# A change to a kernel

A Trainium2 kernel in raw Bass. Each change is traced through the code before it is run; then its result is given, and at the end why.

## The kernel

This version passes the check below. Parts that the changes do not touch are left out, as marked.

~~~python
import math
from contextlib import ExitStack
import numpy as np
import concourse.bass as bass
from concourse import mybir
ds = bass.ds
class Tally:
    def __init__(self, sem):
        self.sem, self.base, self.k = sem, 0, 0
    def up(self, n=1):
        self.k += n
        return self.base + self.k
    def now(self):
        return self.base + self.k
    def enter(self, i, start, per):
        self.start, self.per, self.outer = start, per, self.base + self.k
        self.base, self.k = self.outer + (i - start) * per, 0
    def leave(self, trips):
        assert self.k == self.per, (self.k, self.per)
        self.base, self.k = self.outer + trips * self.per, 0
class Counts:
    def __init__(self, sems):
        self.t = {n: Tally(s) for n, s in sems.items()}
    def up(self, name, n=1):
        return self.t[name].up(n)
    def job(self, s):
        return s, self.t[f"slot{s}"].up()
    def enter(self, i, start, per):
        self.loop = per
        for n, k in per.items():
            self.t[n].enter(i, start, k)
    def leave(self, trips):
        for n in self.loop:
            self.t[n].leave(trips)
PLAN = [("score", 4), ("turn", 0), ("out", 1), ("turn", 1), ("relu", 2), ("score", 5), ("mix", 0),
# ... lines 36 to 41 left out
NO_JOB = ("mix", "relu", "relu next", "columns", "real imaginary", "magnitudes", "half phases",
          "every hidden")
BEFORE = ("hid", "emb", "col1", "qk", "v", "next", "relu next")
AFTER = (("out", 1), ("col2", 0), ("logit", 0))
FIRST = [("first", 0), ("first", 3), ("first", 2), ("first", 1), ("magnitudes", 2), ("emb", 0)]
START = [("columns", 3), ("half phases", 1), ("col1", 0), ("real imaginary", 3), ("qk", 0),
# ... lines 48 to 50 left out
END = [("out", 1), ("every hidden", 0), ("col2", 0), ("logit", 0)]
STEPS = [("residual", 1), ("second norm", 0), ("largest", 2), ("thresholds", 2), ("largest", 3), ("settle", 2),
         ("thresholds", 3), ("largest", 0), ("settle", 3), ("thresholds", 0),
         ("largest", 1), ("settle", 0), ("thresholds", 1), ("residual", 0), ("settle", 1), ("first norm", 0)]
STEPS_BEFORE = tuple((s, d) for s in ("largest", "thresholds", "settle") for d in (0, 1))
STEPS_AFTER = (("residual", 1), "second norm")
def steps(skip=()):
    return [(step, n) for step, n in STEPS
            if not (skip and (AFTER[0] in skip and (step in STEPS_AFTER or (step, n) in STEPS_AFTER)
                              or "next" in skip and (step, n) in STEPS_BEFORE
                              or "emb" in skip and step == "first norm"))]
# ... lines 62 to 75 left out
def per_round(rounds):
    n = {f"slot{s}": 0 for s in range(4)}
    at = 0
    for kind, k in PLAN:
        if kind not in NO_JOB:
            n[f"slot{at % 3}"] += rounds
            at += 1
        elif kind == "mix" and k % 4 == 0:
            n["slot3"] += rounds
    return n
def audio_tower(nc, x, tok_w1, tok_b1, tok_w2, tok_b2, w_qkv, w_out, b_out, w_r, e_w1, e_b1, e_w2, e_b2,
                cos_c, sin_c, out):
    f32, bf16, i32 = mybir.dt.float32, mybir.dt.bfloat16, mybir.dt.int32
    ALU, ACT, AX = mybir.AluOpType, mybir.ActivationFunctionType, mybir.AxisListType
    RMAX, RADD = bass.bass_isa.ReduceOp.max, bass.bass_isa.ReduceOp.add
    P = 128
    B, CH, T = x.shape
    PATCH = 200
    S = -(-T // PATCH)
    BINS = PATCH // 2 + 1
    HALF = PATCH // 2
    HID = tok_w1.shape[1]
    D = tok_w2.shape[1]
    MT = HID // P
    MR = HID - MT * P
    DH = 64
    HALVES = ((0, MR), (DH, DH + MR))
    ROWS = B * CH
    PARTS = ROWS * S // 1024
    NTOK = ROWS * S
    NT = NTOK // P
    G = NTOK // 512
    SEQ = NTOK // B
    HEADS = 8
    INNER = HEADS * DH
    E = w_r.shape[1]
    F = e_w1.shape[2]
    GE = E - 1
    CAP = min(1024, NTOK)
    CT = CAP // P
    EPS = 1e-5
    TINY = 1e-36
    SIGN, PI_BITS = -2147483648, 0x40490FDB
    LOWEST = -3.0e38
    rows2 = nc.dram_tensor("rows2", (NTOK, D), f32, kind="Internal").ap()
    plane = [nc.dram_tensor(f"plane{e}", (NTOK, D), f32, kind="Internal").ap() for e in range(GE)]
    ctx = ExitStack()
    with ctx:
        def sb(name, shape, dt=f32):
            return ctx.enter_context(nc.sbuf_tensor(name, shape, dt))
# ... lines 126 to 190 left out
        NS = 8
# ... lines 192 to 226 left out
        JB = 8
        BITS = 30
# ... lines 229 to 232 left out
        pr = cut([P, E, NT])
        seg32 = cut([P, E, NT])
        sel = cut([P, E, NT], bf16)
# ... lines 236 to 263 left out
        NZ = 2
        z = [cut([P, NT, D]) for i in range(NZ)]
        every_y = z[1]
        every_w = cut([P, NT])
# ... lines 268 to 288 left out
        ps = [ctx.enter_context(nc.psum_tensor(f"ps{i}", [P, 1024], f32)) for i in range(4)]
# ... lines 290 to 303 left out
        sems = {n: None if n.startswith("slot") and n[4:].isdigit() else ctx.enter_context(nc.semaphore(n))
                for n in names}
        block = ctx.enter_context(nc.Block())
        def layernorm(v, c, tiles, to, between):
# ... lines 308 to 313 left out
            v.drain()
            v.tensor_scalar(var_eps[:, :], mv[:, :, 1], EPS, None, ALU.add).then_inc(sems["ve_ok"], 1)
            between()
            v.wait_ge(sems["rstd_ok"], c.up("rstd_ok"))
# ... lines 318 to 322 left out
        def _(sp):
# ... lines 324 to 327 left out
            def part_in(i):
                sp.wait_ge(sems["fold_used"], i + 1)
                sp.dma_start(x_cur[:, :, 0:T], xr[i * (2 * P):(i + 1) * (2 * P), :].rearrange("(t p) n -> p t n", p=P))\
                    .then_inc(sems["x_in"], 16)
# ... lines 332 to 360 left out
            def rows_out(t):
                sp.wait_ge(sems["xn2_ok"], c.up("xn2_ok"))
                sp.dma_start(rows2[ds(t * 512, 512), :].rearrange("(j p) d -> p j d", p=P),
                             xn2[:, :, :]).then_inc(sems["rows_out"], 16)
# ... lines 365 to 376 left out
            def weights_in(e):
                p = e % 2
                sp.wait_ge(sems["ew_used"], e + 1)
                sp.dma_start(ew1[p][:, :], e_w1[e, :, :]).then_inc(sems[f"ew_in{p}"], 16)
                sp.dma_start(ew2[p][:, :, :], e_w2[e, :, :].rearrange("(k f) d -> f k d", f=P))\
                    .then_inc(sems[f"ew_in{p}"], 16)
                sp.dma_start(eb1[p][:, :], e_b1[e, :].rearrange("(k f) -> f k", f=P),
                             allow_slow_non_contiguous=True).then_inc(sems[f"ew_in{p}"], 16)
                sp.dma_start(eb2[p][:, :], e_b2[e, :].partition_broadcast(P)).then_inc(sems[f"ew_in{p}"], 16)
            def scattered(e):
                sp.wait_ge(sems[f"y_out{e % 2}"], (e // 2 + 1) * (16 * CT))
            for e in range(2):
                weights_in(e)
            for e in range(2, GE):
                weights_in(e)
            for e in range(GE - 2, GE):
                scattered(e)
                if e < GE - 1:
                    sp.dma_start(z[0][:, :, :], plane[e].rearrange("(p j) d -> p j d", p=P)).then_inc(sems["z_in0"], 16)
            last = plane[GE - 1].rearrange("(p j) d -> p j d", p=P)
            for q in range(4):
                rows = slice(q * NT // 4, (q + 1) * NT // 4)
# ... lines 399 to 405 left out
        def _(g):
# ... lines 407 to 424 left out
            g.engine_nop().then_inc(sems["const"], 1)
            def power():
                g.wait_ge(sems["ve_ok"], c.up("ve_ok"))
                g.tensor_tensor(rstd[:, :], var_eps[:, :], minus_half[:, :], ALU.pow)\
                    .then_inc(sems["rstd_ok"], 1)
            def anymore(d):
                g.wait_ge(sems["more_ok"], c.up("more_ok"))
                g.sem_inc(sems["pool_held"], 1)
                g.tensor_reduce(more_all[0:1, d, :], more[:, d, :], AX.C, ALU.max)\
                    .then_inc(sems["anymore_ok"], 1)
            def attention_round(skip=()):
                for step, n in steps(skip):
                    if step in ("first norm", "second norm"):
                        power()
                    elif step == "thresholds":
                        anymore(n)
            power()
            anymore(0)
            anymore(1)
            power()
            attention_round(AFTER)
            with g.Fori(0, G // 2 - 2) as r:
                c.enter(r, 0, {"ve_ok": 4, "more_ok": 8})
                for _ in range(2):
                    attention_round()
                c.leave(G // 2 - 2)
            attention_round()
            attention_round(("hid", "emb"))
            attention_round(BEFORE)
            power()
            g.wait_ge(sems["every_w_in"], 64)
            left = vb2
            for n in range(3):
                g.tensor_copy(vb2_part[n][:, :], left[:, :])
                g.drain()
                if n < 2:
                    g.tensor_tensor(vb2_left[:, :], left[:, :], vb2_part[n][:, :], ALU.subtract)
                    left = vb2_left
                    g.drain()
            g.tensor_tensor(vb2_sum[:, :], vb2_part[0][:, :], ident[0:3, 0:1].to_broadcast([3, D]), ALU.mult)
            for n in range(1, 3):
                g.tensor_tensor(vb2_part[n][:, :], vb2_part[n][:, :], ident[0:3, n:n + 1].to_broadcast([3, D]), ALU.mult)
                g.drain()
                g.tensor_tensor(vb2_sum[:, :], vb2_sum[:, :], vb2_part[n][:, :], ALU.add)
                g.drain()
            g.memset(vb2_one[:, :], 1.0)
            g.drain()
            g.engine_nop().then_inc(sems["b2_ok"], 1)
            g.wait_ge(sems["mx_in"], 1)
            g.partition_all_reduce(all_max[:, :], lg_max[:, :], P, RMAX).then_inc(sems["mx_ok"], 1)
            g.wait_ge(sems["sm_in"], 1)
            g.partition_all_reduce(all_sum[:, :], ex_sum[:, :], P, RADD).then_inc(sems["sm_ok"], 1)
            g.wait_ge(sems["ex_ok"], 1)
            g.tensor_copy(vals[:, :, :, 0], iota_r[:, 0:NT].unsqueeze(1).to_broadcast([P, E, NT]))
            g.tensor_copy(vals[:, :, :, 1], iota_p[:, :].unsqueeze(1).to_broadcast([P, E, NT]))
            g.wait_ge(sems["round_ok"], 1)
            g.tensor_tensor(rest[:, :, :], pr[:, :, :], vals[:, :, :, 2], ALU.subtract).then_inc(sems["rest_ok"], 1)
            g.wait_ge(sems["round_ok"], 2)
            g.tensor_tensor(vals[:, :, :, 4], rest[:, :, :], vals[:, :, :, 3], ALU.subtract)
            g.drain()
            g.engine_nop().then_inc(sems["vals_ok"], 1)
            g.wait_ge(sems["rows_out"], 16 * G + 1)
            def gather(e, p, half=range(CT)):
                g.wait_ge(sems["slots_ok"], e + 1)
                g.wait_ge(sems["xg_used"], e + 1)
                g.sem_inc(sems["pool_held"], 1)
                for s in half:
                    g.indirect_dma_start(xg[p][:, s, :], None, rows2[:, :],
                                         bass.IndirectOffsetOnAxis(ap=gather_at[p][:, s:s + 1], axis=0))\
                        .then_inc(sems[f"xg_in{p}"], 16)
            def scatter(e):
                p = e % 2
                g.wait_ge(sems["y_ok"], e * 2 + 1)
                g.sem_inc(sems["pool_held"], 1)
                for s in range(CT):
                    if s == CT // 2:
                        if e:
                            g.wait_ge(sems[f"y_out{1 - p}"], ((e - 1) // 2 + 1) * (16 * CT))
                            g.sem_inc(sems["y_free"], 1)
                        if 0 < e < GE - 1:
                            if e == 1:
                                g.wait_ge(sems["every_ok"], 1)
                                g.sem_inc(sems["pool_held"], 1)
                            else:
                                g.wait_ge(sems["acc"], (e - 1) * 16)
                                g.sem_inc(sems["pool_held"], 1)
                            g.dma_start(h[:, :, :].rearrange("p j d -> p (j d)"),
                                        plane[e - 1].rearrange("(p j) d -> p (j d)", p=P), accum_op=ALU.add,
                                        max_dma_last_dim=8192).then_inc(sems["acc"], 16)
                        g.wait_ge(sems["y_ok"], e * 2 + 2)
                        g.sem_inc(sems["pool_held"], 1)
                    g.indirect_dma_start(plane[e][:, :], bass.IndirectOffsetOnAxis(ap=add_at[p][:, s:s + 1], axis=0),
                                         y[p][:, s, :], None).then_inc(sems[f"y_out{p}"], 16)
            g.sem_inc(sems["y_free"], 2)
            for e in range(4):
                gather(e, e % 2)
            g.wait_ge(sems["planes_in"], 16 * (GE - 1))
            for e in range(GE - 4):
                scatter(e)
                gather(e + 4, e % 2)
            for e in range(GE - 4, GE):
                scatter(e)
            g.engine_nop().then_inc(sems["issued"], 1)
        @block.scalar
        def _(a):
            c = Counts(sems)
            a.dma_start(cosb[:, :], cos_c).then_inc(sems["basis_in"], 16)
            a.dma_start(sinb[:, :], sin_c).then_inc(sems["basis_in"], 16)
            def filled(job):
                a.wait_ge(sems[f"full{job[0]}"], job[1])
            def empty(job, dst, cols, func=ACT.Copy, **kw):
                filled(job)
                s = job[0]
                a.activation(dst, ps[s][:, 0:cols], func, **kw).then_inc(sems[f"free{s}"], 1)
            def every_gelu(i, part, job):
                filled(job)
                s = job[0]
                for q in range(2):
                    m = part * 2 + q
                    last = a.activation(vh[i % 2][:, m, :], ps[s][:, q * 512:(q + 1) * 512], ACT.Gelu,
                                        bias=vb1[:, m:m + 1])
                last.then_inc(sems[f"free{s}"], 1)
            def columns(i):
                for s, (k, dst) in enumerate(((BINS, even_t), (HALF - 1, odd_t))):
                    filled(c.job(s))
                    for t in range(2):
                        last = a.activation(
                            dst[:, t * 512:(t + 1) * 512].rearrange("k (r s) -> k s r", s=S),
                            ps[s][0:k, t * 512:(t + 1) * 512].rearrange("k (s r) -> k s r", s=S), ACT.Copy)
                    last.then_inc(sems[f"free{s}"], 1)
            def real_imaginary(i):
                if i > 1:
                    a.wait_ge(sems["ratio_ok"], i - 1)
                filled(c.job(2))
                a.activation(re[i % 2][:, :], ps[2][0:BINS, :], ACT.Copy)
                a.drain().then_inc(sems["re_ok"], 1)
                filled(c.job(3))
                a.activation(im[i % 2][:, :], ps[3][0:BINS, :], ACT.Identity, bias=zero[0:BINS, :])
                a.drain().then_inc(sems["im_ok"], 1)
                a.activation(re_sq[:, :], ps[2][0:BINS, :], ACT.Square).then_inc(sems["free2"], 1)
                a.activation(im_sq[:, :], ps[3][0:BINS, :], ACT.Square).then_inc(sems["free3"], 1)
                a.drain().then_inc(sems["sq_ok"], 1)
            def magnitudes(i):
                a.wait_ge(sems["msq_ok"], i + 1)
                a.activation(f_mag[:, i * 1024:(i + 1) * 1024], mag_sq[:, :], ACT.Sqrt).then_inc(sems["mag_ok"], 1)
            def half_phases(i):
                a.wait_ge(sems["ratio_ok"], i + 1)
                for t in (2 * i, 2 * i + 1):
                    a.activation(f_ang[:, t * 512:(t + 1) * 512], f_ang[:, t * 512:(t + 1) * 512], ACT.Arctan)\
                        .then_inc(sems["atan_ok"], 1)
            a.wait_ge(sems["zero_ok"], 1)
            columns(0)
            real_imaginary(0)
            columns(1)
            magnitudes(0)
            real_imaginary(1)
            columns(2)
            half_phases(0)
            magnitudes(1)
# ... lines 584 to 586 left out
            def attention_round(t, p, plan=PLAN, skip=()):
                for kind, n, job in walk(c, plan, skip):
                    if kind in ("first", "hid"):
                        filled(job)
                        for m in range(2 * n, min(2 * n + 2, MT)):
                            last = a.activation(hid[:, m, :], ps[job[0]][:, m % 2 * 512:(m % 2 + 1) * 512],
                                                ACT.Gelu, bias=b1c[:, m:m + 1])
                        if 2 * n == MT:
                            for r0, r1 in HALVES:
                                last = a.activation(hid_r[r0:r1, :], ps[job[0]][r0:r1, 0:256],
                                                    ACT.Gelu, bias=b1c[r0:r1, MT:MT + 1])
                        last.then_inc(sems[f"free{job[0]}"], 1)
                    elif kind == "emb":
                        filled(job)
                        a.activation(emb[:, :].rearrange("p (b n) -> p b n", b=2),
                                     ps[job[0]][:, :].rearrange("p (b n) -> p b n", b=2)[:, :, 0:2 * D], ACT.Copy)\
                            .then_inc(sems[f"free{job[0]}"], 1)
                    elif kind == "out":
                        empty(job, att[n][:, :], 2 * D)
                    elif kind == "logit":
                        filled(job)
                        a.activation(lg[:, :, ds((t - 1) * 4, 4)].rearrange("p e j -> p j e"),
                                     ps[job[0]][:, 0:4 * E].rearrange("p (j e) -> p j e", e=E), ACT.Copy)\
                            .then_inc(sems[f"free{job[0]}"], 1)
                    elif kind == "columns":
                        columns(n)
                    elif kind == "real imaginary":
                        real_imaginary(n)
                    elif kind == "magnitudes":
                        magnitudes(n)
                    elif kind == "half phases":
                        half_phases(n)
                    elif kind == "every hidden":
                        a.wait_ge(sems["every_w_in"], 64)
                        every_gelu(0, 0, job)
                    elif kind == "col1":
                        empty(job, xcur[:, :], 512)
                    elif kind == "col2":
                        empty(job, x2_all[:, ds((t - 1) * 512, 512)], 512)
                    elif kind == "qk":
                        empty(job, qk[1 - p][:, 2 * n:2 * n + 2, :].rearrange("p a n -> p (a n)"), 1024,
                              scale=DH ** -0.5 if n < 2 else 1.0)
                    elif kind == "v":
                        empty(job, v_sb[1 - p][:, 2 * n:2 * n + 2, :].rearrange("p a n -> p (a n)"), 1024)
                    elif kind in ("score", "next"):
                        empty(job, sc[n][:, :, :].rearrange("p a n -> p (a n)"), 1024)
                    elif kind in ("relu", "relu next"):
                        a.wait_ge(sems["tau_ok"], (t + 1 if kind == "relu next" else t) * 4 + (n // 2 + 1))
                        for r in range(4):
                            a.activation(prob[n % 2][:, r, :], sc[n][:, r, :], ACT.Relu,
                                         bias=minus_tau[:, n // 2, n % 2 * 4 + r:n % 2 * 4 + r + 1])
                        a.drain().then_inc(sems["relu_ok"], 1)
                    elif kind == "turn":
                        empty(job, prob_t[n % 2][:, :, :].rearrange("p a n -> p (a n)"), 1024)
                    elif kind == "mix" and n % 4 == 3:
                        empty(c.heads, o_t[:, :, :].rearrange("p a n -> p (a n)"), 1024)
            attention_round(-1, 1, FIRST)
# ... lines 644 to 654 left out
            a.wait_ge(sems["ex_in"], 1)
            a.activation(pr[:, :, :], lg[:, :, :], ACT.Exp).then_inc(sems["ex_ok"], 1)
            def halved(n, part, ok):
                a.wait_ge(sems[ok], 1)
                a.activation(half16[:, :, :], part[:, :, :], ACT.Copy)
                a.drain()
                a.activation(vals[:, :, :, 2 + n], half16[:, :, :], ACT.Copy)
                a.drain().then_inc(sems["round_ok"], 1)
            def every_out(i):
                empty(c.job(2), every_y[:, i * 4:(i + 1) * 4, :].rearrange("p j d -> p (j d)"), 512)
            halved(0, pr, "pr_ok")
            every_gelu(0, 1, c.job(3))
            every_gelu(1, 0, c.job(2))
            every_gelu(1, 1, c.job(1))
            every_out(0)
            every_gelu(2, 0, c.job(3))
            every_gelu(2, 1, c.job(1))
            halved(1, rest, "rest_ok")
            every_out(1)
            every_gelu(3, 0, c.job(3))
            every_gelu(3, 1, c.job(1))
            every_out(2)
            every_gelu(4, 0, c.job(3))
            every_gelu(4, 1, c.job(1))
            every_out(3)
            every_gelu(5, 0, c.job(3))
            every_gelu(5, 1, c.job(1))
            every_out(4)
            c.up("slot3", 1)
            every_gelu(6, 0, c.job(3))
            every_gelu(6, 1, c.job(1))
            every_out(5)
            a.drain().then_inc(sems["every_y_ok"], 1)
            c.up("slot0", BITS // 2 + 2)
            def expert_columns():
                empty(c.job(2), xg_t[:, :], 1024)
            def expert_gelus(n, p):
                a.wait_ge(sems[f"ew_in{p}"], (n + 1) * 64)
                for m in range(F // P):
                    empty(c.job(m % 2), eh[:, m, :], 1024, ACT.Gelu, bias=eb1[p][:, m:m + 1])
            expert_columns()
            expert_gelus(0, 0)
            expert_columns()
            c.up("slot3", 2)
            every_gelu(7, 0, c.job(3))
            every_gelu(7, 1, c.job(1))
            every_out(6)
            every_out(7)
            a.drain().then_inc(sems["every_y_ok"], 1)
            for e in range(1, GE):
                expert_gelus(e // 2, e % 2)
                if e + 1 < GE:
                    expert_columns()
        @block.tensor
        def _(t_):
            c = Counts(sems)
            mm = nc.tensor.matmul
            def slot(job):
                c.hidden.pop(job[0], None)
                t_.wait_ge(sems[f"free{job[0]}"], job[1])
                return ps[job[0]]
            def emptied(job):
                t_.wait_ge(sems[f"free{job[0]}"], job[1] + 1)
            def done(job, ins):
                ins.then_inc(sems[f"full{job[0]}"], 1)
            c.hidden = {}
            c.every = {}
            t_.sem_inc(sems["xg_used"], 2)
            t_.wait_ge(sems["const"], 1)
            def spectrum():
# ... lines 725 to 732 left out
                for s, basis, cols in ((2, cosb, even_t), (3, sinb, odd_t)):
# ... lines 734 to 738 left out
                    done(jobs[s], last)
            def every_hidden(i, part, job=None):
                job = job or c.job((2 if i == 1 else 3) if part == 0 else (1 if i else 3))
                c.every[i, part] = job
                o = slot(job)
                for q in range(2):
                    m = part * 2 + q
                    last = mm(o[:, q * 512:(q + 1) * 512], vw1[:, m * P:(m + 1) * P],
                              x2_all[:, i * 512:(i + 1) * 512], start=True, stop=True)
                done(job, last)
            def every_out(i, half):
                if half == 0:
                    if i == 0:
                        t_.wait_ge(sems["b2_ok"], 1)
                    for part in range(2):
                        emptied(c.every[i, part])
                    c.every_o = c.job(2)
                    slot(c.every_o)
                    mm(ps[2][:, 0:512].rearrange("p (j d) -> p j d", d=D), vb2_one[:, :],
                       vb2_sum[:, :].unsqueeze(1).to_broadcast([3, 4, D]), start=True, stop=False)
                for j in (0, 1) if half == 0 else (2, 3):
                    for k in range(F // P):
                        last = mm(ps[2][:, j * D:(j + 1) * D], vh[i % 2][:, k, j * P:(j + 1) * P], vw2[:, k, :],
                                  start=False, stop=(j == 3 and k == F // P - 1))
                if half == 1:
                    done(c.every_o, last)
# ... lines 765 to 904 left out
            def total(n, masks):
                job = c.job(0)
                o = slot(job)
                for k, mask in enumerate(masks):
                    t_.wait_ge(sems["cnt_in"], n + (k + 1))
                    rows = o[:, k * E * JB:(k + 1) * E * JB].rearrange("p (r j) -> p r j", j=JB)
                    for j in range(0, NT, JB):
                        last = mm(rows, ones[:, :], mask[:, :, j:j + JB], start=(j == 0), stop=(j + JB == NT))
                done(job, last)
# ... lines 914 to 944 left out
            def ranks(n, m):
                t_.wait_ge(sems["rk_in"], n + 1)
                job = c.job(0)
                o = slot(job)
                if m is eq:
                    rows = o[:, E * NT:E * (NT + JB)].rearrange("p (r j) -> p r j", j=JB)
                    for j in range(0, NT, JB):
                        mm(rows, ones[:, :], gt[:, :, j:j + JB], start=(j == 0), stop=(j + JB == NT))
                mm(o[:, 0:E * NT], not_before[:, :], m[:, :, :].rearrange("p e j -> p (e j)"), start=True, stop=True)
                done(job, mm(o[:, 512:512 + E * NT], ones[:, :], m[:, :, :].rearrange("p e j -> p (e j)"),
                             start=True, stop=True))
            ranks(0, eq)
            every_out(3, 1)
            ranks(1, sel)
            every_hidden(5, 0)
            every_hidden(5, 1)
            every_out(4, 0)
            def expert_slots(e, quarters=None):
                if quarters is None:
                    t_.wait_ge(sems["hot_ok"], e + 1)
                job = c.job(3)
                o = slot(job)
                for j in range(NT):
                    if quarters is not None and j % (NT // 4) == 0:
                        t_.wait_ge(sems["hot_quarter"], quarters + j // (NT // 4) + 1)
                    last = mm(o[:, 0:5 * CT], lo_hot[:, j, :], hi_val[:, j, :, :].rearrange("p v s -> p (v s)"),
                              start=(j == 0), stop=(j == NT - 1))
                done(job, last)
            def expert_columns(n, p):
                t_.wait_ge(sems[f"xg_in{p}"], (n + 1) * (16 * CT))
                job = c.job(2)
                o = slot(job)
                for s in range(CT):
                    last = nc.tensor.transpose(o[:, s * P:(s + 1) * P], xg[p][:, s, :], ident[:, :])
                done(job, last)
                return job
            def columns_used(job):
                emptied(job)
                t_.sem_inc(sems["xg_used"], 1)
            def expert_hidden(n, p, ahead=None):
                t_.wait_ge(sems[f"ew_in{p}"], (n + 1) * 64)
                jobs = []
                for m in range(F // P):
                    jobs.append(c.job(m % 2))
                    o = slot(jobs[-1])
                    for q in range(CAP // 512):
                        last = mm(o[:, q * 512:(q + 1) * 512], ew1[p][:, m * P:(m + 1) * P],
                                  xg_t[:, q * 512:(q + 1) * 512], start=True, stop=True)
                    done(jobs[-1], last)
                    if m == 1 and ahead is not None:
                        expert_slots(ahead)
                return jobs
            def expert_out(p, hidden):
                for job in hidden:
                    emptied(job)
                job = c.job(3)
                o = slot(job)
                for s in range(CT):
                    for k in range(F // P):
                        last = mm(o[:, s * D:(s + 1) * D], eh[:, k, s * P:(s + 1) * P], ew2[p][:, k, :],
                                  start=(k == 0), stop=(k == F // P - 1))
                    if s + 1 == CT // 2:
                        last.then_inc(sems["out_half"], 1)
                done(job, last)
            expert_slots(0, quarters=0)
            every_out(4, 1)
            every_hidden(6, 0)
            expert_slots(1, quarters=4)
            every_hidden(6, 1)
            every_out(5, 0)
            every_out(5, 1)
            columns_used(expert_columns(0, 0))
            hidden = expert_hidden(0, 0, 2)
            columns = expert_columns(0, 1)
            every_hidden(7, 0)
            every_hidden(7, 1)
            every_out(6, 0)
            expert_slots(3)
            every_out(6, 1)
            columns_used(columns)
            expert_out(0, hidden)
            every_out(7, 0)
            every_out(7, 1)
            for e in range(1, GE):
                hidden = expert_hidden(e // 2, e % 2)
                if e + 1 < GE:
                    columns = expert_columns((e + 1) // 2, (e + 1) % 2)
                    if e + 3 < GE:
                        expert_slots(e + 3)
                    columns_used(columns)
                expert_out(e % 2, hidden)
        @block.vector
        def _(v):
            c = Counts(sems)
            def filled(job):
                v.wait_ge(sems[f"full{job[0]}"], job[1])
                return ps[job[0]]
            def emptied(job):
                v.wait_ge(sems[f"free{job[0]}"], job[1] + 1)
            def free(job, ins):
                ins.then_inc(sems[f"free{job[0]}"], 1)
            v.sem_inc(sems["ew_used"], 2)
            v.wait_ge(sems["const"], 1)
            v.memset(x_cur[:, :, T:S * PATCH], 0.0)
# ... lines 1049 to 1052 left out
            def fold(i):
                xv = x_cur[:, :, :].rearrange("p t (s n) -> p (t s) n", n=PATCH)
                if i:
                    for s in range(2):
                        v.wait_ge(sems[f"full{s}"], i)
                v.wait_ge(sems["x_in"], (i + 1) * 16)
                v.tensor_copy(even[:, :, 0:BINS:HALF], xv[:, :, 0:BINS:HALF])
                v.tensor_tensor(even[:, :, 1:HALF], xv[:, :, 1:HALF], xv[:, :, PATCH - 1:HALF:-1], ALU.add)\
                    .then_inc(sems["fold"], 1)
                v.tensor_tensor(odd[:, :, :], xv[:, :, 1:HALF], xv[:, :, PATCH - 1:HALF:-1], ALU.subtract)\
                    .then_inc(sems["fold"], 1)
                v.drain().then_inc(sems["fold_used"], 1)
            def features(groups):
                for t in groups:
                    v.wait_ge(sems["atan_ok"], t + 1)
                    fa = f_ang[:, t * 512:(t + 1) * 512]
                    v.scalar_tensor_tensor(fa, fa, 2.0, f_cor[t // 2][:, t % 2 * 512:(t % 2 + 1) * 512],
                                           ALU.mult, ALU.add).then_inc(sems["feat_ok"], 1)
            def squares(i):
                r, m = re[i % 2], im[i % 2]
# ... lines 1073 to 1076 left out
                v.wait_ge(sems["re_ok"], i + 1)
                v.scalar_tensor_tensor(f_cor[i], r[:, :], 0.0, pi_im[:, :], ALU.is_lt, ALU.mult)
                v.wait_ge(sems["sq_ok"], i + 1)
                if i:
# ... lines 1081 to 1083 left out
            def ratios(i):
                part = slice(i * 1024, (i + 1) * 1024)
                r, m = re[i % 2], im[i % 2]
                v.wait_ge(sems["mag_ok"], i + 1)
                v.scalar_tensor_tensor(den[:, :].bitcast(i32), r[:, :].bitcast(i32), SIGN,
                                       f_mag[:, part].bitcast(i32), ALU.bitwise_and, ALU.bitwise_or)
                v.drain()
                v.tensor_tensor(den[:, :], den[:, :], r[:, :], ALU.add)
                v.drain()
                v.reciprocal(den[:, :], den[:, :])
                v.drain()
                v.tensor_tensor(f_ang[:, part], m[:, :], den[:, :], ALU.mult).then_inc(sems["ratio_ok"], 1)
            def largest(d, jobs, heads=(0, 1)):
                for u in heads:
                    emptied(jobs[u])
                v.sem_inc(sems["held"], 1)
                if 0 in heads:
                    v.drain()
                for r in range(4 * heads[0], 4 * heads[-1] + 4):
                    v.max(top[d % 2][:, r, 0:8], sc[2 * d + r // 4][:, r % 4, :])
# ... lines 1104 to 1132 left out
                v.sem_inc(sems["held"], 1)
# ... lines 1134 to 1185 left out
            def go_on():
                return v.value_load(go[0:1, 0:1], min_val=0, max_val=1) > 0
            def rest_of_refinement(d):
                newton(d)
                with v.If(go_on()):
                    newton(d)
                    with v.If(go_on()):
                        with v.Fori(0, 24):
                            with v.If(go_on()):
                                newton(d)
                            v.drain()
                        v.drain()
                v.drain()
            settled = Tally(None)
            def settle(d, more_follow):
                v.wait_ge(sems["anymore_ok"], c.up("anymore_ok"))
                v.sem_inc(sems["held"], 1)
# ... lines 1203 to 1214 left out
                nc.switch_bb(f"settled{n}")
                v.tensor_scalar(minus_tau[:, d, :], tau[:, d, :], -1.0, None, ALU.mult).then_inc(sems["tau_ok"], 1)
            def attention_round(t, skip=(), last=False):
                jobs = {(k, n): job for k, n, job in walk(c, PLAN, skip)}
                mine = steps(skip)
                closing = [n for step, n in mine if step == "settle"][-1]
                if not ahead:
                    ahead.append(v.mark_branch_hint_location())
                def pair(n):
                    kind, u = ("next", 2 * n) if n < 2 else ("score", 2 * n)
                    return [jobs[kind, u], jobs[kind, u + 1]]
                begun = None
                for (step, n), (following, after) in zip(mine, mine[1:] + [(None, None)]):
                    if step == "largest":
                        largest(n, pair(n), (1,) if n == begun else (0, 1))
                    elif step == "thresholds" and following == "largest":
                        begun = after
                        laced_thresholds(n, after, pair(after)[0])
                    elif step == "thresholds":
                        thresholds(n)
                    elif step == "settle":
                        settle(n, n != closing or not last)
                    elif step == "residual":
                        residual(jobs["out", n], t - n, n)
                    elif step == "second norm":
                        begun = 2
                        second_norm(t - 1, lambda: largest(2, pair(2), (0,)))
                    elif step == "first norm":
                        first_norm(jobs["emb", 1], t + 2)
            def residual(job, t, b):
                emptied(job)
                tiles = h[:, ds(t * 4 + 2 * b, 2), :]
                v.tensor_tensor(tiles, tiles, att[b][:, :].rearrange("p (j d) -> p j d", d=D), ALU.add)
            def first_norm(job, t):
                tiles = emb[:, :].rearrange("p (j d) -> p j d", d=D)
                emptied(job)
                v.sem_inc(sems["held"], 1)
                def kept():
                    v.tensor_tensor(h[:, ds(t * 4, 4), :], tiles, bob[:, :].unsqueeze(1).to_broadcast([P, 4, D]), ALU.add)
                layernorm(v, c, tiles, xn, kept).then_inc(sems["xn_ok"], 1)
            def second_norm(t, between):
                v.wait_ge(sems["rows_out"], t * 16 + 1)
                v.sem_inc(sems["held"], 1)
                layernorm(v, c, h[:, ds(t * 4, 4), :], xn2, between).then_inc(sems["xn2_ok"], 1)
# ... lines 1259 to 1316 left out
            v.drain()
            v.tensor_scalar(var_eps[:, :], mv[:, :, 1], EPS, None, ALU.add).then_inc(sems["ve_ok"], 1)
            v.wait_ge(sems["rows_out"], (G - 1) * 16 + 1)
            v.sem_inc(sems["held"], 1)
# ... lines 1321 to 1332 left out
            def over_tokens(m):
                return m[:, :].unsqueeze(2).to_broadcast([P, E, NT])
            def flat(m):
                return m[:, :, :].rearrange("p e j -> p (e j)")
# ... lines 1337 to 1340 left out
            v.wait_ge(sems["ex_ok"], 1)
            v.tensor_reduce(ex_sum[:, :], pr[:, :, :], AX.X, ALU.add).then_inc(sems["sm_in"], 1)
            v.wait_ge(sems["sm_ok"], 1)
            v.reciprocal(all_sum[:, :], all_sum[:, :])
            v.drain()
            v.tensor_tensor(pr[:, :, :], pr[:, :, :], over_tokens(all_sum), ALU.mult).then_inc(sems["pr_ok"], 1)
            def add_up(counts, rows):
                v.tensor_reduce(counts, ps[0][:, 0:rows * JB].rearrange("p (r j) -> p r j", j=JB), AX.X, ALU.add)\
                    .then_inc(sems["free0"], 1)
# ... lines 1350 to 1379 left out
            def ranks(mask):
                v.drain().then_inc(sems["rk_in"], 1)
                filled(c.job(0))
                if mask is eq:
                    v.tensor_reduce(above_thr[:, :], ps[0][:, E * NT:E * (NT + JB)].rearrange("p (r j) -> p r j", j=JB),
                                    AX.X, ALU.add)
                v.tensor_tensor_scan(flat(rank), flat(seg32), ps[0][:, 512:512 + E * NT], 0.0, ALU.mult, ALU.add)
                v.drain()
                if mask is eq:
                    v.tensor_scalar(wanted[:, :], above_thr[:, :], -1.0, float(CAP), ALU.mult, ALU.add)
                v.tensor_tensor(flat(rank), flat(rank), ps[0][:, 0:E * NT], ALU.add).then_inc(sems["free0"], 1)
                v.drain()
# ... lines 1392 to 1407 left out
            v.sem_inc(sems["held"], 1)
            def compared(j0, j1):
                for j in range(j0, j1):
                    v.tensor_scalar(lo_hot[:, j, :], iota_b[:, :], lo_e[:, j:j + 1], None, ALU.is_equal)
            def one_hots(e, first=False, quarters=False):
                v.tensor_copy(lo_e[:, :], lo_f[:, ds(e, 1), :].rearrange("p e j -> p (e j)"))
                v.drain()
                hi = hi_f[:, ds(e, 1), :].rearrange("p e j -> p (e j)")
                va = vals[:, ds(e, 1), :, :].rearrange("p e j n -> p (e j) n")
                if not first and not quarters:
                    compared(0, NT)
                v.tensor_tensor(hi_hot[:, :, :], iota_r[:, 1:CT + 1].unsqueeze(1).to_broadcast([P, NT, CT]),
                                hi.unsqueeze(2).to_broadcast([P, NT, CT]), ALU.is_equal)
                v.drain()
                v.tensor_tensor(hi_val[:, :, :, :], hi_hot[:, :, :].unsqueeze(2).to_broadcast([P, NT, 5, CT]),
                                va.unsqueeze(3).to_broadcast([P, NT, 5, CT]), ALU.mult)
                for q in range(4 if quarters else 0):
                    compared(q * NT // 4, (q + 1) * NT // 4)
                    v.drain().then_inc(sems["hot_quarter"], 1)
                for q in range(4 if first else 0):
                    rows = slice(q * NT // 4, (q + 1) * NT // 4)
                    v.tensor_tensor(lo_hot[:, rows, :], iota_b[:, :].unsqueeze(1).to_broadcast([P, NT // 4, P]),
                                    lo_e[:, rows].unsqueeze(2).to_broadcast([P, NT // 4, P]), ALU.is_equal)
                    v.drain().then_inc(sems["hot_quarter"], 1)
                v.drain().then_inc(sems["hot_ok"], 1)
            def slots(n, p, first=False):
                e = n * 2 + p
                job = c.job(3)
                free(job, v.tensor_copy(parts[:, :, :].rearrange("p v s -> p (v s)"), filled(job)[:, 0:5 * CT]))
                v.drain()
                if not first:
                    v.wait_ge(sems[f"xg_in{p}"], n * (16 * CT))
                v.scalar_tensor_tensor(gather_at[p][:, :], parts[:, 0, :], float(P), parts[:, 1, :], ALU.mult, ALU.add)
                v.drain().then_inc(sems["slots_ok"], 1)
                v.tensor_tensor(parts[:, 2, :], parts[:, 2, :], parts[:, 3, :], ALU.add)
                v.scalar_tensor_tensor(slot_i[:, ds(e, 1), :].rearrange("p e s -> p (e s)"), parts[:, 1, :], float(NT),
                                       parts[:, 0, :], ALU.mult, ALU.add)
                v.drain()
                v.tensor_tensor(slot_w[:, ds(e, 1), :].rearrange("p e s -> p (e s)"), parts[:, 2, :], parts[:, 4, :],
                                ALU.add)
                v.drain()
            def weighted(n, p):
                e = n * 2 + p
                v.wait_ge(sems[f"ew_in{p}"], (n + 1) * 64)
                v.wait_ge(sems["y_free"], e + 1)
                job = c.job(3)
                v.tensor_copy(add_at[p][:, :], slot_i[:, ds(e, 1), :].rearrange("p e s -> p (e s)"))
                w = slot_w[:, ds(e, 1), :].rearrange("p e s -> p (e s)")
                v.wait_ge(sems[f"ew_in{p}"], (n + 1) * 64)
                for half in range(2):
                    if half == 0:
                        v.wait_ge(sems["out_half"], e + 1)
                        v.sem_inc(sems["held"], 1)
                    else:
                        filled(job)
                        v.sem_inc(sems["held"], 1)
                    s0, s1 = half * CT // 2, (half + 1) * CT // 2
                    o3 = ps[3][:, s0 * D:s1 * D].rearrange("p (s d) -> p s d", d=D)
                    v.tensor_tensor(o3, o3, eb2[p][:, :].unsqueeze(1).to_broadcast([P, CT // 2, D]), ALU.add)
                    v.drain()
                    weigh = v.tensor_tensor(y[p][:, s0:s1, :], o3,
                                            w[:, s0:s1].unsqueeze(2).to_broadcast([P, CT // 2, D]), ALU.mult)
                    if half == 1:
                        free(job, weigh)
                        v.sem_inc(sems["ew_used"], 1)
                    v.drain().then_inc(sems["y_ok"], 1)
            def every_added(groups):
                for j in range(groups.start * 4, groups.stop * 4):
                    v.scalar_tensor_tensor(h[:, j, :], every_y[:, j, :], every_w[:, j:j + 1], h[:, j, :],
                                           ALU.mult, ALU.add)
            c.up("slot3", 5)
            one_hots(0, first=True)
            slots(0, 0, first=True)
            c.up("slot3", 1)
            one_hots(1, quarters=True)
            slots(0, 1, first=True)
            one_hots(2)
            slots(1, 0)
            c.up("slot3", 1)
            one_hots(3)
            slots(1, 1)
            v.tensor_tensor(every_w[:, :], pr[:, E - 1, :], sel[:, E - 1, :], ALU.mult)
            v.wait_ge(sems["every_y_ok"], 1)
            v.drain()
            every_added(range(0, 6))
            weighted(0, 0)
            v.wait_ge(sems["every_y_ok"], 2)
            v.sem_inc(sems["held"], 1)
            every_added(range(6, 8))
            v.drain().then_inc(sems["every_ok"], 1)
            for e in range(4, GE):
                one_hots(e)
                slots(e // 2, e % 2)
                weighted((e - 3) // 2, (e - 3) % 2)
            for e in range(GE - 3, GE):
                weighted(e // 2, e % 2)
            v.wait_ge(sems["issued"], 1)
            v.sem_inc(sems["held"], 1)
            v.wait_ge(sems["acc"], 16 * (GE - 2))
            v.sem_inc(sems["held"], 1)
            v.wait_ge(sems["z_in0"], 16)
            v.sem_inc(sems["held"], 1)
            v.tensor_tensor(h[:, :, :], h[:, :, :], z[0][:, :, :], ALU.add).then_inc(sems["z_used"], 1)
            v.drain()
            for q in range(4):
                rows = slice(q * NT // 4, (q + 1) * NT // 4)
                v.wait_ge(sems[f"zq_in{q}"], 16)
                v.sem_inc(sems["held"], 1)
                v.tensor_tensor(h[:, rows, :], h[:, rows, :], z[1][:, rows, :], ALU.add)\
                    .then_inc(sems["z_used"], 1)
_INS = ['x', 'L0_tok_w1', 'L0_tok_b1', 'L0_tok_w2', 'L0_tok_b2', 'L0_attn_W_qkv', 'L0_attn_W_out', 'L0_attn_b_out',
        'L0_ffn_Wr', 'L0_ffn_W1', 'L0_ffn_b1', 'L0_ffn_W2', 'L0_ffn_b2']
_OUT = ((16, 256, 128), 'float32')
def spectrum_bases(patch=200):
    k, n = np.arange(patch // 2 + 1), np.arange(patch // 2 + 1)
    angle = 2.0 * np.pi * ((n[:, None] * k[None, :]) % patch) / patch
    cosines, sines = np.cos(angle), -np.sin(angle)
    sines[:, 0] = 0.0
    sines[:, -1] = 0.0
    return cosines.astype(np.float32), sines[1:-1].astype(np.float32)
def build(nc, shapes):
    args = [nc.dram_tensor(f"in_{n}_dram", shape, dt, kind="ExternalInput").ap() for n, shape, dt in shapes]
    cosines, sines = spectrum_bases()
    cos_c = nc.dram_tensor("cosines", cosines.shape, mybir.dt.float32, kind="ExternalInput").ap()
    sin_c = nc.dram_tensor("sines", sines.shape, mybir.dt.float32, kind="ExternalInput").ap()
    out = nc.dram_tensor("out_0_dram", _OUT[0], mybir.dt.float32, kind="ExternalOutput").ap()
    audio_tower(nc, *args, cos_c, sin_c, out)
# ... lines 1535 to 1550 left out
~~~

## The check

Each version is built for the chip and then run in the instruction-level simulator with its race detector on. The run must end, and the outputs must be finite and agree with the reference within bounds. A version can fail by a data race, a semaphore race, a deadlock, NaN or inf, wrong values, a read of memory that it has not written, or a refusal by the build. The simulator fills memory that was never written with NaN and refuses most reads of bytes that still belong to an earlier tile.

## Change 1, to the kernel above

~~~diff
--- before.py
+++ after.py
@@ -451,7 +451,6 @@
             attention_round()
             attention_round(("hid", "emb"))
             attention_round(BEFORE)
-            power()
             g.wait_ge(sems["every_w_in"], 64)
             left = vb2
             for n in range(3):
@@ -470,6 +469,7 @@
             g.memset(vb2_one[:, :], 1.0)
             g.drain()
             g.engine_nop().then_inc(sems["b2_ok"], 1)
+            power()
             g.wait_ge(sems["mx_in"], 1)
             g.partition_all_reduce(all_max[:, :], lg_max[:, :], P, RMAX).then_inc(sems["mx_ok"], 1)
             g.wait_ge(sems["sm_in"], 1)
@@ -492,6 +492,7 @@
                     g.indirect_dma_start(xg[p][:, s, :], None, rows2[:, :],
                                          bass.IndirectOffsetOnAxis(ap=gather_at[p][:, s:s + 1], axis=0))\
                         .then_inc(sems[f"xg_in{p}"], 16)
+                    g.drain()
             def scatter(e):
                 p = e % 2
                 g.wait_ge(sems["y_ok"], e * 2 + 1)
@@ -515,6 +516,7 @@
                         g.sem_inc(sems["pool_held"], 1)
                     g.indirect_dma_start(plane[e][:, :], bass.IndirectOffsetOnAxis(ap=add_at[p][:, s:s + 1], axis=0),
                                          y[p][:, s, :], None).then_inc(sems[f"y_out{p}"], 16)
+                    g.drain()
             g.sem_inc(sems["y_free"], 2)
             for e in range(4):
                 gather(e, e % 2)
@@ -677,6 +679,7 @@
             every_gelu(4, 0, c.job(3))
             every_gelu(4, 1, c.job(1))
             every_out(3)
+            a.drain().then_inc(sems["every_y_ok"], 1)
             every_gelu(5, 0, c.job(3))
             every_gelu(5, 1, c.job(1))
             every_out(4)
@@ -981,7 +984,7 @@
             def columns_used(job):
                 emptied(job)
                 t_.sem_inc(sems["xg_used"], 1)
-            def expert_hidden(n, p, ahead=None):
+            def expert_hidden(n, p, ahead=None, behind=1):
                 t_.wait_ge(sems[f"ew_in{p}"], (n + 1) * 64)
                 jobs = []
                 for m in range(F // P):
@@ -991,7 +994,7 @@
                         last = mm(o[:, q * 512:(q + 1) * 512], ew1[p][:, m * P:(m + 1) * P],
                                   xg_t[:, q * 512:(q + 1) * 512], start=True, stop=True)
                     done(jobs[-1], last)
-                    if m == 1 and ahead is not None:
+                    if m == behind and ahead is not None:
                         expert_slots(ahead)
                 return jobs
             def expert_out(p, hidden):
@@ -1014,7 +1017,7 @@
             every_out(5, 0)
             every_out(5, 1)
             columns_used(expert_columns(0, 0))
-            hidden = expert_hidden(0, 0, 2)
+            hidden = expert_hidden(0, 0, 2, behind=0)
             columns = expert_columns(0, 1)
             every_hidden(7, 0)
             every_hidden(7, 1)
@@ -1026,12 +1029,9 @@
             every_out(7, 0)
             every_out(7, 1)
             for e in range(1, GE):
-                hidden = expert_hidden(e // 2, e % 2)
+                hidden = expert_hidden(e // 2, e % 2, e + 3 if e + 3 < GE else None)
                 if e + 1 < GE:
-                    columns = expert_columns((e + 1) // 2, (e + 1) % 2)
-                    if e + 3 < GE:
-                        expert_slots(e + 3)
-                    columns_used(columns)
+                    columns_used(expert_columns((e + 1) // 2, (e + 1) % 2))
                 expert_out(e % 2, hidden)
         @block.vector
         def _(v):
@@ -1481,25 +1481,28 @@
             c.up("slot3", 1)
             one_hots(1, quarters=True)
             slots(0, 1, first=True)
+            v.tensor_tensor(every_w[:, :], pr[:, E - 1, :], sel[:, E - 1, :], ALU.mult)
             one_hots(2)
+            v.wait_ge(sems["every_y_ok"], 1)
+            v.sem_inc(sems["held"], 1)
+            every_added(range(0, 4))
             slots(1, 0)
             c.up("slot3", 1)
             one_hots(3)
-            slots(1, 1)
-            v.tensor_tensor(every_w[:, :], pr[:, E - 1, :], sel[:, E - 1, :], ALU.mult)
-            v.wait_ge(sems["every_y_ok"], 1)
-            v.drain()
-            every_added(range(0, 6))
-            weighted(0, 0)
             v.wait_ge(sems["every_y_ok"], 2)
             v.sem_inc(sems["held"], 1)
-            every_added(range(6, 8))
-            v.drain().then_inc(sems["every_ok"], 1)
+            every_added(range(4, 6))
+            slots(1, 1)
             for e in range(4, GE):
                 one_hots(e)
+                weighted((e - 4) // 2, (e - 4) % 2)
                 slots(e // 2, e % 2)
-                weighted((e - 3) // 2, (e - 3) % 2)
-            for e in range(GE - 3, GE):
+                if e == 4:
+                    v.wait_ge(sems["every_y_ok"], 3)
+                    v.sem_inc(sems["held"], 1)
+                    every_added(range(6, 8))
+                    v.drain().then_inc(sems["every_ok"], 1)
+            for e in range(GE - 4, GE):
                 weighted(e // 2, e % 2)
             v.wait_ge(sems["issued"], 1)
             v.sem_inc(sems["held"], 1)
~~~

### Trace

1. The diff, in order.
 - GpSimd: the last `power()` (waits `ve_ok`, reads `var_eps`, writes `rstd`, increments `rstd_ok`) moves below the `vb2_*` arithmetic and the `b2_ok` increment.
 - GpSimd: `g.drain()` after each indirect DMA in `gather` (`xg`, `xg_in`) and `scatter` (`plane`, `y_out`).
 - Scalar: a further `every_y_ok` increment after `every_out(3)`.
 - Tensor: `expert_hidden` gets `behind`. Job S2 moves to after m=0, and S(e+3) moves from after `expert_columns` to after m=1 of `expert_hidden(e)`. `columns_used` follows its transposes at once.
 - Vector: `every_w` is written earlier. `every_added` is split 0-4, 4-6, 6-8 behind `every_y_ok` 1, 2, 3. `weighted(e-4)` stands between `one_hots(e)` and `slots(e)`. `every_ok` moves into trip e=4, and the tail has four `weighted` calls.

2. Do the engines still count PSUM slot 3 alike? S is `expert_slots`, H is `every_hidden`, O is `expert_out`. Tensor: S0, H(6,0), S1, S2, H(7,0), S3, O0, then trip e=1 gives S4, O1; e=2 gives S5, O2. The last trip with `e + 3 < GE` is e=GE-4: S(GE-1), O(GE-4), followed by O(GE-3), O(GE-2), O(GE-1). Vector: S0, up 1, S1, S2, up 1, S3, then e=4 gives O0, S4; e=5 gives O1, S5; e=GE-1 gives O(GE-5), S(GE-1); the tail gives O(GE-4) to O(GE-1). The lists agree. Scalar's `c.up` calls and jobs are unaltered. S2 at m=0 uses slot 3 while the hidden jobs use 0 and 1, so those orders also stand.

3. Can `one_hots` overwrite `lo_hot` or `hi_val` under TensorE? `one_hots(3)` follows `slots(1, 0)`, whose `filled(job)` waits for S2. `one_hots(4)` follows `slots(1, 1)`, waiting for S3. In a middle trip, `one_hots(e)` follows `slots(e-1)`. S(e-1) has completed each time.

4. Does the wait for `every_y_ok` 1 before `slots(1, 0)` form a cycle? Scalar reaches that increment after `every_out(3)`, which Tensor issues before `expert_slots(0)`. It needs nothing from S2. Value 2 comes after `every_out(5)`; Tensor issues `every_out(5, 1)` after S1, which `slots(0, 1)` has already consumed. `one_hots(2)` and `one_hots(3)` stand before those two waits, so TensorE's `hot_ok` 3 and 4 are also supplied.

5. Value 3 needs `every_out(7)`. Tensor issues it after O0, and O0 needs slot 3 freed by `slots(1, 1)`, which is before the wait. In trip 4, S4 needs `hot_ok` 5 from `one_hots(4)` and slot 3 from `weighted(0, 0)`; both precede `slots(2, 0)`. Scalar reaches `expert_gelus(0, 1)` after `every_out(7)`, with no return dependency on Vector's `every_ok`. No cycle.

6. Is enough data ready for each split? `every_out(i)` writes columns 4i to 4i+3. After `every_out(3)` columns 0-15 are written and `every_added(range(0, 4))` reads exactly those; value 2 covers 16-23 and value 3 covers 24-31. Each increment rides on `a.drain()`. All come from Scalar in order, so no other increment can satisfy the wrong wait.

7. `every_w` is written, then `one_hots(2)` drains several times before `every_added` reads it. Its inputs `pr` and `sel` were already normalised and selected before the ranks of `sel`. The placement of `every_w` is by `cut`, whose base is partly left out; an alias cannot be judged.

8. Can `every_ok` hang GpSimd? `scatter(1)` first needs `y_ok` 3, from `weighted(0, 1)` in trip 5. `every_ok` was raised in trip 4. The accumulating DMA on `h` therefore starts after all additions and their drain. This requires GE at least 5. E is not printed; with GE 4 the loop would be empty. `CAP = min(1024, NTOK)` with 4096 output tokens suggests more experts, but this is not proof.

9. The lag of four: `weighted(k)` needs `y_free` k+1. The start gives 2, `scatter(k-1)` brings it to k+1. Before it comes `gather(k+2)`, needing `slots_ok` k+3 (`slots(k+2)`, two trips earlier than `weighted(k)`) and `xg_used` k+3 (2 plus columns 0 to k, the last used in Tensor trip k-1, before O(k)). For k=2: 3, given by `scatter(1)` before its wait on `every_ok`. For k=GE-1: `scatter(GE-2)` supplies GE. `y[p]` and `add_at[p]` are free by then, since the `y_out` wait precedes the `y_free` increment.

10. Weights: `expert_hidden(e)` needs `weights_in(e)`, hence `ew_used` e+1, hence `weighted(e-2)`. Vector does this in trip e+2, after `slots(e+1)`. S(e+1) is in Tensor trip e-2, and O(e-2) in that trip too. Both are earlier than Tensor trip e. S(e+3) inside trip e needs only O(e-1) freed and `one_hots(e+3)`. For e=1 this was step 5. The order has no loop.

11. `gather(e)` reuse: `slots(4)` waits `xg_in0` for 2·16·CT, from gathers 0 and 2. Gather 2 needs `slots_ok` 3 and `xg_used` 3; `slots(1, 0)` and columns 0 provide them. `gather(4)` follows `scatter(0)`, whose `y_ok` 1 and 2 come from `weighted(0, 0)` before `slots(4)`. Columns 4 in trip 3 get it. `xg_t` is rewritten by Scalar only after all gelus of the preceding expert, so its readers have finished.

12. The added drains act on the Pool engine between DMA issues. `xg_in` and `y_out` remain the completion semaphores, so they remove no data dependency; they need no peer.

13. Moved `power()`: Vector now waits for `rstd_ok` until the `vb2` arithmetic ends, which needs `every_w_in` 64. Would SP load those weights only after the last `rows_out`, which waits on `xn2_ok`? That would hang. The loads are in left-out lines. Printed evidence: Scalar's `END` puts "every hidden", with its `every_w_in` wait, between `out` and `col2`, filling the norm's gap; this suggests early loads but does not prove it. The count in `power()` stays the same.

14. The move also lets `vb2_part`, `vb2_left` and `vb2_sum` be written before `ve_ok`. They are written after `every_w_in` only. Their buffers are declared in left-out lines, so an overlap with attention buffers is not shown. `b2_ok` now rises earlier, after its drain, so the reader in `every_out(0, 0)` is still covered.

15. Weighing: every printed chain closes. The riskiest new access is the early `every_added` into `h`, closed against the accumulating DMA by `g.wait_ge(sems["every_ok"], 1)`; the riskiest new wait is the last `power()` behind `every_w_in`, which the printed lines do not contradict. The remaining doubt is over hidden placement or load order. A pass is forecast.

Verdict before the run: it passes the check (chance of passing: 77 in 100).

### Result

The version passed the check. It also gave the right result on a Trainium2 chip.

## Why change 1 passed

A near version deadlocked:

~~~text
DeadlockException: Deadlock detected!
simulate(): machine quiescent with 41 timeline(s) still parked — deadlock:
  Core 0: DVE waits for PL, PL waits for DVE.
  The program has branches, so an instruction said to be still to come may never run.
  Core 0: DVE is stuck at I-12749 (TensorCopy
~~~

From that version to this one:

~~~diff
--- before.py
+++ after.py
@@ -1503,5 +1503,5 @@
                     every_added(range(6, 8))
                     v.drain().then_inc(sems["every_ok"], 1)
-            for e in range(GE - 3, GE):
+            for e in range(GE - 4, GE):
                 weighted(e // 2, e % 2)
             v.wait_ge(sems["issued"], 1)
~~~

The change makes `weighted` lag four experts behind `one_hots`. The loop `for e in range(4, GE)` now calls `weighted((e - 4) // 2, (e - 4) % 2)`, which covers experts 0 to GE-5. `for e in range(GE - 4, GE)` must supply the last four, GE-4 to GE-1.

The near version starts its tail at GE-3, so expert GE-4 is never weighted. After expert GE-5, `y_ok` stands at 2(GE-4), while `scatter(GE-4)` waits for `e * 2 + 1`, that is 2(GE-4)+1. Pool parks there. `weighted` of GE-3 waits for `y_free` GE-2, which only the middle of `scatter(GE-4)` would give, since `y_free` starts at 2 and each scatter from 1 on adds one. Its `ew_in` wait is not the obstacle: `ew_used` has reached GE-2, which `weights_in(GE-3)` needs.

The message says DVE and PL wait for each other, with DVE at a TensorCopy. That is likely `v.tensor_copy(add_at[p][:, :], ...)`, the first compute instruction after those waits; the message does not name the semaphore. The deciding rule comes from the code: each scatter needs two `y_ok` increments from its own `weighted` call. The passing version, with every expert weighted once in order, supplies them, and it gave the right result on the chip too.

The trace in hindsight. The forecast was right. Steps 2 and 9 decided it: step 2 counts the tail as O(GE-4) to O(GE-1), and step 9 gives `y_free` k+1 from `scatter(k-1)`, the link on which the near version stops. Their recounts agree with the code. 

Step 7 rests on left-out lines for `sel` being "selected before the ranks"; the printed code shows only that `wanted` is formed inside `ranks(eq)` and that `sel` feeds the second ranks. Step 8 guessed that GE is at least 5, step 13 that the `every_w_in` loads come early, and step 14 left the `vb2_*` buffers open. The pass settles that GE exceeds 4 and that the moved `power()` does not hang; no harmful overlap in steps 7 or 14 showed in the check or on the chip.

To carry over. When a software-pipelined loop gets a longer lag, recount which indices the loop and its tail cover together, and check that each consumer's semaphore count is reached by the call for its own index.
